# A change to a kernel

A Trainium2 kernel in Tile. Each change is traced through the code before it is run; then its result is given, and at the end why.

## The inputs

The reference program's inputs, by name, type and shape:

~~~text
x: float32 [4, 256, 56, 56]
L0_conv_w1: float32 [32, 256]
L0_conv_b1: float32 [32]
L0_conv_w2: float32 [32, 256]
L0_conv_b2: float32 [32]
L0_conv_w3: float32 [256, 256]
L0_conv_b3: float32 [256]
L0_conv_wp: float32 [2, 2]
L0_conv_bp: float32 [2]
L0_conv_bn1_g: float32 [34]
L0_conv_bn1_b: float32 [34]
L0_conv_bn1_m: float32 [34]
L0_conv_bn1_v: float32 [34]
L0_conv_cw1: float32 [32, 34]
L0_conv_bn2_g: float32 [32]
L0_conv_bn2_b: float32 [32]
L0_conv_bn2_m: float32 [32]
L0_conv_bn2_v: float32 [32]
L0_conv_cw2: float32 [32, 32]
L0_conv_cb2: float32 [32]
L1_attn_qkv_w: float32 [768, 256]
L1_attn_qkv_b: float32 [768]
L1_attn_proj_w: float32 [256, 256]
L1_attn_proj_b: float32 [256]
L1_ffn_attention_mask: float32 [8, 1, 1, 4096]
L1_ffn_wr: float32 [256, 1]
L1_ffn_br: float32 [1]
L1_ffn_w1: float32 [256, 1024]
L1_ffn_b1: float32 [1024]
L1_ffn_w2: float32 [1024, 256]
L1_ffn_b2: float32 [256]
~~~

## The kernel

This version passes the check below. Parts that the changes do not touch are left out, as marked.

~~~python
from contextlib import ExitStack
import concourse.bass as bass
import concourse.tile as tile
from concourse import mybir
from concourse._compat import with_exitstack
F32 = mybir.dt.float32
BF16 = mybir.dt.bfloat16
F32R = mybir.dt.float32r
AF = mybir.ActivationFunctionType
ALU = mybir.AluOpType
AX = mybir.AxisListType
PSUM = bass.MemoryType.PSUM
DRAM = bass.MemoryType.DRAM
P = 128
NB = 4
C = 256
H = W = 56
HW = H * W
KS = 7
PAD = 3
KK = KS * KS
WP = W + 2 * PAD
REL = 32
SH = 8
BN_EPS = GN_EPS = 1e-5
LN_EPS = 1e-5
NH = 8
DH = 32
SCALE = DH**-0.5
CSHIFT = 5.0
FF = 4 * C
TOPK = int(0.5 * HW) - 1
# ... lines 33 to 42 stand in the diff
COL = {name: i for i, name in enumerate(COLS)}
def view(t, offset, dims):
    return bass.AP(t.tensor, t.offset + offset, [list(t.ap[0])] + [list(d) for d in dims])
def bn_affine(nc, pool, par, n, eps, tag):
    s = pool.tile([n, 1], F32, tag=f"{tag}s", name=f"{tag}s")
    nc.scalar.activation(s, par[:, 3:4], AF.Sqrt, bias=eps)
    nc.vector.reciprocal(s, s)
    nc.vector.tensor_tensor(s, s, par[:, 0:1], ALU.mult)
    t = pool.tile([n, 1], F32, tag=f"{tag}t", name=f"{tag}t")
# ... lines 52 to 315 stand in the diff
        nc.tensor.matmul(p[:, 0, :n], mean_w, src[:, c], start=c == 0, stop=c == 1)
    xc = pool.tile([P, 2, width], F32, tag="ln_xc", name=f"ln_xc_{at}")
    nc.vector.tensor_tensor(
        xc[:, :, :n], src, p[:, 0:1, :n].to_broadcast([P, 2, n]), ALU.subtract
    )
    nc.scalar.activation(dst, xc[:, :, :n], AF.Square)
    for c in range(2):
        nc.tensor.matmul(p[:, 1, :n], mean_w, dst[:, c], start=c == 0, stop=c == 1)
    rs = pool.tile([P, 1, width], F32, tag="ln_rs", name=f"ln_rs_{at}")
    nc.scalar.activation(rs[:, 0, :n], p[:, 1, :n], AF.Sqrt, bias=eps)
    nc.vector.reciprocal(rs[:, 0, :n], rs[:, 0, :n])
# ... lines 327 to 335 stand in the diff
    const = ctx.enter_context(tc.tile_pool(name="attn_const", bufs=1))
    tp = ctx.enter_context(tc.tile_pool(name="t", bufs=1))
    lnp = ctx.enter_context(tc.tile_pool(name="attn_ln", bufs=3))
    kp = ctx.enter_context(tc.tile_pool(name="kphi", bufs=2))
    qp = ctx.enter_context(tc.tile_pool(name="q", bufs=1))
    smp = ctx.enter_context(tc.tile_pool(name="attn_small", bufs=2))
    sqp = ctx.enter_context(tc.tile_pool(name="sq", bufs=3))
    outp = ctx.enter_context(tc.tile_pool(name="attn_out", bufs=2))
    mm = ctx.enter_context(tc.tile_pool(name="attn_mm", bufs=1, space=PSUM))
    ftp = ctx.enter_context(tc.tile_pool(name="attn_ft", bufs=2, space=PSUM))
    accp = ctx.enter_context(tc.tile_pool(name="attn_acc", bufs=1, space=PSUM))
    HR = DH // 2
    par = const.tile([P, len(COLS)], F32, name="apar")
    nc.sync.dma_start(par, d["par"])
    col = lambda name: par[:, COL[name] : COL[name] + 1]
    ident = const.tile([P, P], F32, name="aident")
    nc.sync.dma_start(ident, d["ident"])
    wkv = const.tile([P, 2, 2, 2 * P], F32, name="wkv")
    nc.sync.dma_start(wkv, d["kv_wT"].rearrange("(c p) g o -> p c g o", p=P))
    wq = const.tile([P, 2, C], F32, name="wq")
    nc.sync.dma_start(wq, d["q_wT"].rearrange("(c p) o -> p c o", p=P))
    wo = const.tile([P, 2, C], F32, name="wo")
    nc.sync.dma_start(wo, d["proj_wT"].rearrange("(c p) o -> p c o", p=P))
    kvb = const.tile([P, 2, 2, P], F32, name="kvb")
    nc.sync.dma_start(kvb, d["kv_b"].to_broadcast([P, 2, 2, P]))
    nc.vector.tensor_scalar(kvb[:, :, 0], kvb[:, :, 0], SCALE, None, ALU.mult)
    eps = const.tile([P, 1], F32, name="aeps")
    nc.vector.memset(eps, LN_EPS)
# ... lines 364 to 368 left out
    with tc.tile_pool(name="attn_load", bufs=1) as lp:
        for i, (dst, name, n) in enumerate(
            ((psel, "pair_sum", 8), (psel16, "pair_sum16", 2), (hbc, "head_bc", 4))
        ):
            x = lp.tile([P, n, P], F32, name=f"al{i}")
            nc.sync.dma_start(x, d[name].rearrange("n p o -> p n o"))
            nc.vector.tensor_copy(dst, x)
    bd = [[const.tile([P, P], F32, name=f"bd{i}_{g}") for i in range(3)] for g in range(2)]
# ... lines 377 to 382 left out
    for b in range(NB):
        xn = tp.tile([P, 2, HW], F32, tag="xn", name=f"xn{b}")
        for m in range(NT):
            mn = min(P, HW - m * P)
            f = slice(m * P, m * P + mn)
            at = f"{b}_{m}"
            if m % 4 == 0:
                n = min(4 * P, HW - m * P)
                t = lnp.tile([P, 2, 4 * P], F32, tag="t", name=f"t_{at}", bufs=2)
                nc.sync.dma_start(
                    t[:, :, :n], xs[b, :, m * P : m * P + n].rearrange("(c p) f -> p c f", p=P)
                )
            p = mm.tile([P, 2, P], F32, tag="mm", name=f"tt_{at}")
            for c in range(2):
                nc.tensor.transpose(p[:mn, c], t[:, c, m % 4 * P : m % 4 * P + mn], ident)
            st = lnp.tile([P, 6], F32, tag="st", name=f"st_{at}")
            nc.vector.bn_stats(st[:mn], p[:mn].rearrange("p c f -> p (c f)"))
            mv = lnp.tile([P, 2], F32, tag="mv", name=f"mv_{at}")
            nc.vector.bn_aggr(mv[:mn], st[:mn])
            rs = lnp.tile([P, 1], F32, tag="rs", name=f"rs_{at}")
            nc.scalar.activation(rs[:mn], mv[:mn, 1:2], AF.Sqrt, bias=eps[:mn])
            nc.vector.reciprocal(rs[:mn], rs[:mn])
            xt = lnp.tile([P, 2, P], F32, tag="xt", name=f"xt_{at}")
            nc.vector.tensor_scalar(
                xt[:mn], p[:mn], mv[:mn, 0:1], rs[:mn], ALU.subtract, ALU.mult
            )
            p = mm.tile([P, 2, P], F32, tag="mm", name=f"tx_{at}")
            for c in range(2):
                nc.tensor.transpose(p[:, c, :mn], xt[:mn, c], ident[:mn, :mn])
            nc.scalar.activation(xn[:, :, f], p[:, :, :mn], AF.Copy)
        oT = tp.tile([P, 2, HW], F32, tag="oT", name=f"oT{b}")
        for g in range(2):
            bg = f"{b}_{g}"
            acc = accp.tile([P, 2, 512], F32, tag="T", name=f"T_{bg}")
            GO = 512 - DH - 1
            for m in range(NT):
                mn = min(P, HW - m * P)
                f = slice(m * P, m * P + mn)
                at = f"{bg}_{m}"
                p = mm.tile([P, 2, P], F32, tag="mm", name=f"kv_{at}")
                for c in range(2):
                    nc.tensor.matmul(
                        p[:mn].rearrange("p c f -> p (c f)"), xn[:, c, f], wkv[:, c, g],
# ... lines 426 to 430 left out
                nc.vector.scalar_tensor_tensor(
                    phi[:mn, :, :DH], p[:mn, 0].rearrange("p (h i) -> p h i", i=DH), SCALE,
                    kvb[:mn, g, 0].rearrange("p (h i) -> p h i", i=DH), ALU.mult, ALU.add,
                )
                nc.vector.tensor_tensor(v[:mn], p[:mn, 1], kvb[:mn, g, 1], ALU.add)
                nc.gpsimd.tensor_copy(phi[:mn, :, K0 : K0 + DH], phi[:mn, :, :DH])
                for eng, h0, h1 in ((nc.vector, 0, 3), (nc.gpsimd, 3, 4)):
                    e = phi[:mn, h0:h1]
                    eng.tensor_tensor(
                        view(e, KR, [[NF, h1 - h0], [DH, 17], [1, DH]]),
                        view(e, 0, [[NF, h1 - h0], [0, 17], [1, DH]]),
                        view(e, 0, [[NF, h1 - h0], [1, 17], [1, DH]]),
                        ALU.mult,
                    )
                for i, (o, n) in enumerate(((K0, NA), (K0 + NA, NBF))):
                    for h in range(4):
                        r = slice(h * DH, (h + 1) * DH)
                        nc.tensor.matmul(
                            acc[r, i, :n], v[:mn, r], phi[:mn, h, o : o + n],
                            start=m == 0, stop=i == 1 and m == NT - 1,
                        )
                for h in range(4):
                    r = slice(h * DH, (h + 1) * DH)
                    nc.tensor.matmul(
                        acc[r, 0, GO:], phi[:mn, h, :DH], phi[:mn, h, K0 : K0 + DH + 1],
                        start=False, stop=m == NT - 1,
                    )
            lo = smp.tile([P, 2 * DH], F32, tag="lo", name=f"lo_{bg}")
# ... lines 459 to 495 left out
            p = mm.tile([P, 4, P], F32, tag="mm", name=f"tm_{bg}")
# ... lines 497 to 500 left out
            p = mm.tile([P, P], F32, tag="mm", name=f"tl_{bg}")
# ... lines 502 to 512 left out
                p = mm.tile([P, CH], F32, tag="mm", name=f"pq_{at}")
# ... lines 514 to 525 left out
                p = mm.tile([P, CH], F32, tag="mm", name=f"py_{at}")
# ... lines 527 to 568 left out
            ahead = squares(*steps[0])
            for i_step, (q, j) in enumerate(steps):
# ... lines 571 to 573 left out
                if i_step + 1 < len(steps):
                    ahead = squares(*steps[i_step + 1])
# ... lines 576 to 586 left out
                pr = mm.tile([P, CH], F32, tag="mm", name=f"pr_{at}")
# ... lines 588 to 603 left out
                p = mm.tile([P, CH], F32, tag="mm", name=f"po_{b}_{q}_{c}")
# ... lines 605 to 614 left out
def ffn_layer(ctx: ExitStack, tc: tile.TileContext, d, ts: bass.AP, out: bass.AP):
    nc = tc.nc
    const = ctx.enter_context(tc.tile_pool(name="ffn_const", bufs=1))
    tp = ctx.enter_context(tc.tile_pool(name="ft", bufs=2))
    up = ctx.enter_context(tc.tile_pool(name="u", bufs=2))
    rp = ctx.enter_context(tc.tile_pool(name="rank", bufs=2))
    lnp = ctx.enter_context(tc.tile_pool(name="ffn_ln", bufs=2))
    hp = ctx.enter_context(tc.tile_pool(name="h", bufs=2))
    cp = ctx.enter_context(tc.tile_pool(name="cmp", bufs=4))
    mm = ctx.enter_context(tc.tile_pool(name="ffn_mm", bufs=2, space=PSUM))
    ps1 = ctx.enter_context(tc.tile_pool(name="ffn_ps1", bufs=2, space=PSUM))
    ps2 = ctx.enter_context(tc.tile_pool(name="ffn_ps2", bufs=1, space=PSUM))
    par = const.tile([P, len(COLS)], F32, name="fpar")
    nc.sync.dma_start(par, d["par"])
    col = lambda name: par[:, COL[name] : COL[name] + 1]
    w1 = const.tile([P, 2, FF], F32, name="fw1")
    nc.sync.dma_start(w1, d["ffn_w1"].rearrange("(c p) o -> p c o", p=P))
    w2 = const.tile([P, FF // P, C], F32, name="fw2")
    nc.sync.dma_start(w2, d["ffn_w2"].rearrange("(c p) o -> p c o", p=P))
    ident = const.tile([P, P], F32, name="fident")
    nc.sync.dma_start(ident, d["ident"])
# ... lines 636 to 638 left out
    nc.vector.memset(mean_w, 1.0 / C)
    eps = const.tile([P, 1], F32, name="feps")
    nc.vector.memset(eps, LN_EPS)
# ... lines 642 to 644 left out
    for c in range(2):
        nc.vector.tensor_copy(wr[:, c], col(f"wr_{c}").to_broadcast([P, P]))
    full = HW // P
    for b in range(NB):
        t = tp.tile([P, 2, HW], F32, tag="t", name=f"ft{b}")
        u = up.tile([P, 2, HW], F32, tag="u", name=f"u{b}")
        wrow = rp.tile([P, HW], F32, tag="wrow", name=f"wrow{b}")
        for q in range(NCH):
            f = slice(q * CH, (q + 1) * CH)
            nc.sync.dma_start(t[:, :, f], ts[b, :, f].rearrange("(c p) f -> p c f", p=P))
        for q in range(NCH):
            f = slice(q * CH, (q + 1) * CH)
            at = f"f{b}_{q}"
            layer_norm(nc, mm, lnp, mean_w, eps, t[:, :, f], u[:, :, f], CH, CH, at)
# ... lines 659 to 661 left out
            nc.scalar.activation(wrow[:, f], p[:, :CH], AF.Identity, bias=col("br"))
            nc.gpsimd.tensor_tensor(t[:, :, f], t[:, :, f], u[:, :, f], ALU.add)
        wcol = rp.tile([P, NT], F32, tag="wcol", name=f"wcol{b}")
        for m in range(0, full, 8):
            e = min(full, m + 8)
            diag = rp.tile([P, 8, P], F32, tag="diag", name=f"diag{b}_{m}", bufs=1)
            nc.vector.tensor_tensor(
                diag[:, : e - m], wrow[:, m * P : e * P].rearrange("p (t f) -> p t f", f=P),
                ident.unsqueeze(1).to_broadcast([P, e - m, P]), ALU.mult,
            )
            nc.vector.tensor_reduce(wcol[:, m:e], diag[:, : e - m], AX.X, ALU.add)
        if full < NT:
            n = HW - full * P
            last = rp.tile([P, 8, P], F32, tag="diag", name=f"last{b}", bufs=1)
            nc.vector.tensor_tensor(
                last[:n, 0, :n], wrow[:n, full * P :], ident[:n, :n], ALU.mult
            )
            nc.vector.tensor_reduce(wcol[:n, full:], last[:n, 0, :n], AX.X, ALU.add)
        for q in range(NCH):
            f0, f1 = q * CH, (q + 1) * CH
            at = f"{b}_{q}"
            pr = ps1.tile([P, 512], F32, tag="ps1", name=f"pr_{at}")
            for m in range(NT):
                m0 = m * P
                mn = min(P, HW - m0)
                before = cp.tile([P, CH], BF16, tag="cmp", name=f"cmp_{at}_{m}")
# ... lines 688 to 697 left out
                if a < z:
                    eq = cp.tile([P, P], BF16, tag="eq", name=f"eq_{at}_{m}")
                    nc.vector.scalar_tensor_tensor(
                        eq[:mn, : z - a], wrow[:mn, a:z], wj, later[:mn, a - m0 : z - m0],
                        ALU.is_le, ALU.mult,
# ... lines 703 to 707 left out
                nc.tensor.matmul(
                    pr[:, :CH], ones[:mn], before[:mn], start=m == 0, stop=m == NT - 1
                )
            mw = cp.tile([P, CH], F32, tag="mw", name=f"mw_{at}", bufs=2)
            nc.vector.scalar_tensor_tensor(
                mw, pr[:, :CH], float(TOPK), wrow[:, f0:f1], ALU.is_lt, ALU.mult
            )
            h = hp.tile([P, FF // P, CH], F32, tag="h", name=f"h_{at}")
            for k in range(0, FF // P, 2):
                p = mm.tile([P, 2, 512], F32, tag="mm", name=f"ph_{at}_{k}")
                for i in range(2):
                    for c in range(2):
                        nc.tensor.matmul(
                            p[:, i, :CH], w1[:, c, (k + i) * P : (k + i + 1) * P],
                            u[:, c, f0:f1], start=c == 0, stop=c == 1,
                        )
                    nc.scalar.activation(
                        h[:, k + i], p[:, i, :CH], AF.Gelu_apprx_tanh, bias=col(f"fb1_{k + i}")
# ... lines 726 to 728 left out
            for c in range(2):
                for k in range(FF // P):
                    nc.tensor.matmul(
                        p[:, c, :CH], w2[:, k, c * P : (c + 1) * P], h[:, k],
                        start=k == 0, stop=k == FF // P - 1,
                    )
                nc.vector.scalar_tensor_tensor(
                    y[:, c], p[:, c, :CH], col(f"fb2_{c}"), mw, ALU.add, ALU.mult
                )
            nc.vector.tensor_tensor(y, y, t[:, :, f0:f1], ALU.add)
            nc.sync.dma_start(out[b, :, f0:f1].rearrange("(c p) f -> p c f", p=P), y)
def tile_hybrid(tc: tile.TileContext, d, out: bass.AP):
    with tc.tile_pool(name="scratch", bufs=1, space=DRAM) as dram:
        xs = dram.tile([NB, C, HW], F32, name="xs")
        ts = dram.tile([NB, C, HW], F32, name="ts")
        conv_layer(tc, d, xs)
        attn_layer(tc, d, xs, ts)
        ffn_layer(tc, d, ts, out)
def layouts(inputs):
    import numpy as np
    f = lambda k: np.asarray(inputs[k])
    c = lambda k: f(f"L0_conv_{k}")
    rep = lambda a: np.tile(a, NB)
    cols = {}
# ... lines 753 to 763 stand in the diff
    halves("fb1", f("L1_ffn_b1"), 8)
    halves("fb2", f("L1_ffn_b2"))
    cols["br"] = np.tile(f("L1_ffn_br"), P)
    halves("wr", f("L1_ffn_wr")[:, 0])
    def diag(w):
        out = np.zeros((P, P), np.float32)
        for n in range(NB):
            out[n * REL : (n + 1) * REL, n * REL : (n + 1) * REL] = w.T
        return out
# ... lines 773 to 778 stand in the diff
    head_sum = (i[:, None] // DH == np.arange(DH)[None, :] // (DH // 4)).astype(np.float32)
    head_bc = np.stack(
        [(i[:, None] == DH * q + 8 * (i[None, :] // DH)).astype(np.float32) for q in range(4)]
    )
    def pair_sums():
        s = np.zeros((2, 4, 2, 2, DH, 4, DH), np.float32)
        for e in range(2):
            for r in range(DH // 2):
                for a in range(DH):
                    s[e, r // 4, :, e, a, r % 4, a] = 1
                    s[e, r // 4, :, e, (a + r) % DH, r % 4, a] = 1
        return s.reshape(8, P, P)
    def pair_sums16():
        s = np.zeros((2, 2, 2, DH, 2, 2, DH), np.float32)
        for t in range(2):
            for e in range(2):
                for a in range(DH):
                    s[t, :, e, a, t, e, a] = 1
                    s[t, :, e, (a + DH // 2) % DH, t, e, a] = 1
        return s.reshape(2, P, P)
    g = np.arange(P) // (C // 32)
    cw1 = c("cw1")
    return {
        "x": f("x").reshape(NB, C, HW),
        "par": np.stack([cols[k] for k in COLS], axis=1),
        "par_pos": np.repeat(
            np.stack([c(f"bn1_{k}")[REL:] for k in "gbmv"], axis=1), KK, axis=0
        ),
        "ident": np.eye(P, dtype=np.float32),
        "gavg": (g[:, None] == g[None, :]).astype(np.float32) / np.float32(C // 32),
        "later": (np.arange(P)[None, :] > np.arange(P)[:, None]).astype(np.float32),
        "loc": np.stack(
            [
                np.broadcast_to(reflected(W)[None, :], (WP, WP)),
                np.broadcast_to(reflected(H)[:, None], (WP, WP)),
            ]
# ... lines 815 to 825 stand in the diff
        "q_wT": f("L1_attn_qkv_w")[:C].T,
        "pair_sum": pair_sums(),
        "pair_sum16": pair_sums16(),
        "head_sum": head_sum,
        "head_bc": head_bc,
        "proj_wT": f("L1_attn_proj_w").T,
        "ffn_w1": f("L1_ffn_w1"),
        "ffn_w2": f("L1_ffn_w2"),
    }
def kernel(**inputs):
    import numpy as np
    import concourse.bacc as bacc
    from concourse.bass_utils import run_bass_kernel_spmd
    nc = bacc.Bacc("TRN2", target_bir_lowering=False, num_devices=1)
    arrays, d = {}, {}
    for name, a in layouts(inputs).items():
        a = np.ascontiguousarray(a)
        arrays[f"in_{name}"] = a
        d[name] = nc.dram_tensor(
            f"in_{name}", a.shape, mybir.dt.from_np(a.dtype), kind="ExternalInput"
        ).ap()
    out = nc.dram_tensor("out", (NB, C, HW), F32, kind="ExternalOutput").ap()
# ... lines 848 to 850 left out
    return r.results[0]["out"].reshape(NB, C, H, W)
~~~

## The check

Each version is built for the chip and then run in the instruction-level simulator with its race detector on. The run must end, and the outputs must be finite and agree with the reference within bounds. A version can fail by a data race, a semaphore race, a deadlock, NaN or inf, wrong values, a read of memory that it has not written, or a refusal by the build. The simulator fills memory that was never written with NaN and refuses most reads of bytes that still belong to an earlier tile. Tile gives a tile its slot at its first write; tiles of one tag take their slots in the order in which the code first writes them, while other ready work may be reordered; a deadlock over slots is found when the kernel is built.

## Change 1, to the kernel above

~~~diff
--- before.py
+++ after.py
@@ -33,10 +33,14 @@
 CH = 8 * W
 NCH = HW // CH
 NT = (HW + P - 1) // P
+UR = 4
+UF = UR * W
+NU = H // UR
+NR = 2 * KS
 COLS = (
     [f"bn1_{k}" for k in "gbmv"]
     + [f"bn2_{k}" for k in "gbmv"]
-    + ["b1", "b2", "cb2", "b3_0", "b3_1", "q_0", "q_1", "k_0", "k_1", "pb_0", "pb_1"]
+    + ["b12", "cb2", "b3_0", "b3_1", "q_0", "q_1", "k_0", "k_1", "pb_0", "pb_1"]
     + [f"fb1_{i}" for i in range(8)]
     + ["fb2_0", "fb2_1", "br", "wr_0", "wr_1"]
 )
@@ -52,264 +56,330 @@
     nc.vector.tensor_tensor(t, s, par[:, 2:3], ALU.mult)
     nc.vector.tensor_tensor(t, par[:, 1:2], t, ALU.subtract)
     return s, t
+def split(nc, h, l, x):
+    nc.vector.tensor_copy(h, x)
+    nc.gpsimd.tensor_tensor(l, x, h.bitcast(F32), ALU.subtract)
 @with_exitstack
 def conv_layer(ctx: ExitStack, tc: tile.TileContext, d, xs: bass.AP):
     nc = tc.nc
     x = d["x"]
     const = ctx.enter_context(tc.tile_pool(name="conv_const", bufs=1))
     dram = ctx.enter_context(tc.tile_pool(name="conv_dram", bufs=1, space=DRAM))
-    x3d = dram.tile([P, SH, H, WP], F32, name="x3d")
+    RW = SH * WP
+    x3d = [dram.tile([WP, REL, RW], F32, name=f"x3d{n}") for n in range(NB)]
+    a1d = [dram.tile([REL, HW], F32, name=f"a1d{n}") for n in range(NB)]
+    a2d = [dram.tile([REL, WP * WP], F32, name=f"a2d{n}") for n in range(NB)]
     ppd = dram.tile([2, WP, WP], F32, name="ppd")
-    posd = dram.tile([2, KK, HW], F32, name="posd")
+    phl = dram.tile([2, 2, KS, KS, HW], F32, name="phl")
+    posd = dram.tile([NU, REL, NR, UF], F32, name="posd")
     par = const.tile([P, len(COLS)], F32, name="par")
     nc.sync.dma_start(par, d["par"])
     pposs = const.tile([2 * KK, 4], F32, name="pposs")
     nc.scalar.dma_start(pposs, d["par_pos"])
-    ident = const.tile([P, P], F32, name="ident")
-    nc.scalar.dma_start(ident, d["ident"])
     gavg = const.tile([P, P], F32, name="gavg")
     nc.scalar.dma_start(gavg, d["gavg"])
-    w12 = const.tile([P, 2, 2, REL], F32, name="w12")
-    nc.scalar.dma_start(w12[:, 0], d["w1T"].rearrange("(c p) o -> p c o", p=P))
-    nc.scalar.dma_start(w12[:, 1], d["w2T"].rearrange("(c p) o -> p c o", p=P))
+    w12 = const.tile([P, 2, 2 * REL], F32, name="w12")
+    nc.scalar.dma_start(w12, d["w12T"].rearrange("(c p) o -> p c o", p=P))
     w3 = const.tile([P, 2, C], F32, name="w3")
     nc.scalar.dma_start(w3, d["w3T"].rearrange("(c p) o -> p c o", p=P))
     cw1 = const.tile([P, P], F32, name="cw1")
     nc.scalar.dma_start(cw1, d["cw1_diag"])
-    cw1p = const.tile([2, P], F32, name="cw1p")
-    nc.scalar.dma_start(cw1p, d["cw1_pos"])
     cw2 = const.tile([P, P], F32, name="cw2")
     nc.scalar.dma_start(cw2, d["cw2_diag"])
+    stk = const.tile([P, 2, REL], F32, name="stk")
+    nc.scalar.dma_start(stk, d["stack"])
     eps = const.tile([P, 1], F32, name="eps")
     nc.vector.memset(eps, GN_EPS)
+    cw1p = const.tile([P, P], F32R, name="cw1p")
     col = lambda name: par[:, COL[name] : COL[name] + 1]
-    a1 = const.tile([P, HW], F32, name="a1")
-    a2 = const.tile([P, WP, WP], F32, name="a2")
+    s1, t1 = bn_affine(nc, const, par[:, 0:4], P, eps, "bn1")
+    s2, t2 = bn_affine(nc, const, par[:, 4:8], P, eps, "bn2")
+    sh = const.tile([P, 1], F32, name="sh")
+    nc.vector.tensor_tensor(sh, s1, col("b12"), ALU.mult)
+    nc.vector.tensor_tensor(sh[:REL], sh[:REL], t1[:REL], ALU.add)
     with ExitStack() as pre:
-        xp = pre.enter_context(tc.tile_pool(name="x", bufs=NB))
-        sp = pre.enter_context(tc.tile_pool(name="pre_small", bufs=2))
-        stp = pre.enter_context(tc.tile_pool(name="stag", bufs=2))
-        ps = pre.enter_context(tc.tile_pool(name="pre_psum", bufs=4, space=PSUM))
-        pss = pre.enter_context(tc.tile_pool(name="pre_psum_small", bufs=2, space=PSUM))
-        xn = []
-        for n in range(NB):
-            t = xp.tile([P, 2, HW], F32, tag="x", name=f"x{n}")
-            for c in range(2):
-                eng = nc.sync if c == 0 else nc.scalar
-                eng.dma_start(t[:, c], x[n, c * P : (c + 1) * P])
-            xn.append(t)
-        s1, t1 = bn_affine(nc, const, par[:, 0:4], P, eps, "bn1")
-        s2, t2 = bn_affine(nc, const, par[:, 4:8], P, eps, "bn2")
-        sh1 = const.tile([P, 1], F32, name="sh1")
-        nc.vector.tensor_scalar(sh1, s1, col("b1"), t1, ALU.mult, ALU.add)
-        sh2 = const.tile([P, 1], F32, name="sh2")
-        nc.vector.tensor_scalar(sh2, s1, col("b2"), None, ALU.mult)
-        with tc.tile_pool(name="pos", bufs=1) as pp:
-            wp = pp.tile([2, 2], F32, name="wp")
-            nc.sync.dma_start(wp, d["wpT"])
-            bp = pp.tile([2, 1], F32, name="bp")
-            nc.sync.dma_start(bp, d["bp"])
-            ppf = ppd.rearrange("j h w -> j (h w)")
-            for i in range(0, WP * WP, CH):
-                n = min(CH, WP * WP - i)
-                loc = pp.tile([2, CH], F32, tag="loc", name=f"loc{i}", bufs=3)
-                nc.sync.dma_start(loc[:, :n], d["loc"][:, i : i + n])
-                pst = pss.tile([P, CH], F32, tag="small", name=f"pst{i}")
-                nc.tensor.matmul(pst[:2, :n], wp, loc[:, :n], start=True, stop=True)
-                pt = pp.tile([2, CH], F32, tag="pt", name=f"pt{i}", bufs=3)
-                nc.scalar.activation(pt[:, :n], pst[:2, :n], AF.Identity, bias=bp)
-                nc.sync.dma_start(ppf[:, i : i + n], pt[:, :n])
-            cen = pp.tile([2 * KK, H, W], F32, name="cen")
-            shf = pp.tile([2 * KK, H, W], F32, name="shf")
+        pp = pre.enter_context(tc.tile_pool(name="pos", bufs=1))
+        pss = pre.enter_context(tc.tile_pool(name="pos_psum", bufs=2, space=PSUM))
+        wp = pp.tile([2, 2], F32, name="wp")
+        nc.sync.dma_start(wp, d["wpT"])
+        bp = pp.tile([2, 1], F32, name="bp")
+        nc.sync.dma_start(bp, d["bp"])
+        wpos = pp.tile([P, P], F32, name="wpos")
+        nc.sync.dma_start(wpos, d["cw1_pos"])
+        part = pp.tile([P, 2], F32, name="part")
+        nc.sync.dma_start(part, d["part"])
+        wh = pp.tile([P, P], F32R, name="wh")
+        wl = pp.tile([P, P], F32R, name="wl")
+        split(nc, wh, wl, wpos)
+        wt = pp.tile([P, P], F32, name="wt")
+        nc.vector.tensor_scalar(wt, wh.bitcast(F32), part[:, 0:1], None, ALU.mult)
+        nc.vector.scalar_tensor_tensor(
+            cw1p, wl.bitcast(F32), part[:, 1:2], wt, ALU.mult, ALU.add
+        )
+        ppf = ppd.rearrange("j h w -> j (h w)")
+        for i in range(0, WP * WP, CH):
+            n = min(CH, WP * WP - i)
+            loc = pp.tile([2, CH], F32, tag="loc", name=f"loc{i}", bufs=3)
+            nc.sync.dma_start(loc[:, :n], d["loc"][:, i : i + n])
+            pst = pss.tile([P, CH], F32, tag="small", name=f"pst{i}")
+            nc.tensor.matmul(pst[:2, :n], wp, loc[:, :n], start=True, stop=True)
+            pt = pp.tile([2, CH], F32, tag="pt", name=f"pt{i}", bufs=3)
+            nc.scalar.activation(pt[:, :n], pst[:2, :n], AF.Identity, bias=bp)
+            nc.sync.dma_start(ppf[:, i : i + n], pt[:, :n])
+        cen = pp.tile([2 * KK, H, W], F32, name="cen")
+        shf = pp.tile([2 * KK, H, W], F32, name="shf")
+        for j in range(2):
+            nc.sync.dma_start(
+                cen[j * KK : (j + 1) * KK],
+                ppd[j, PAD : PAD + H, PAD : PAD + W].unsqueeze(0).to_broadcast([KK, H, W]),
+            )
+            for ki in range(KS):
+                src = ppd[j, ki : ki + H, 0:W]
+                r = j * KK + ki * KS
+                nc.scalar.dma_start(
+                    shf[r : r + KS],
+                    bass.AP(src.tensor, src.offset, [[1, KS], [WP, H], [1, W]]),
+                )
+        sp1, tp1 = bn_affine(nc, const, pposs, 2 * KK, eps[: 2 * KK], "bnp")
+        nc.vector.tensor_tensor(cen, cen, shf, ALU.subtract)
+        nc.scalar.activation(cen, cen, AF.Relu, bias=tp1, scale=sp1)
+        ph = pp.tile([2 * KK, HW], F32R, name="ph")
+        pl = pp.tile([2 * KK, HW], F32R, name="pl")
+        split(nc, ph, pl, cen.rearrange("p h w -> p (h w)"))
+        for i, t in enumerate((ph, pl)):
+            nc.sync.dma_start(phl[i].rearrange("j a b f -> (j a b) f"), t.bitcast(F32))
+        for g in range(4):
             for j in range(2):
-                nc.sync.dma_start(
-                    cen[j * KK : (j + 1) * KK],
-                    ppd[j, PAD : PAD + H, PAD : PAD + W].unsqueeze(0).to_broadcast([KK, H, W]),
-                )
-                for ki in range(KS):
-                    src = ppd[j, ki : ki + H, 0:W]
-                    r = j * KK + ki * KS
-                    nc.scalar.dma_start(
-                        shf[r : r + KS],
-                        bass.AP(src.tensor, src.offset, [[1, KS], [WP, H], [1, W]]),
-                    )
-            sp1, tp1 = bn_affine(nc, const, pposs, 2 * KK, eps[: 2 * KK], "bnp")
-            nc.vector.tensor_tensor(cen, cen, shf, ALU.subtract)
-            nc.scalar.activation(cen, cen, AF.Relu, bias=tp1, scale=sp1)
-            nc.sync.dma_start(
-                posd.rearrange("j k f -> (j k) f"), cen.rearrange("p h w -> p (h w)")
-            )
-        for n in range(NB):
-            mv = sp.tile([P, 2, 2], F32, tag="mv", name=f"mv{n}")
-            for c in range(2):
-                st = sp.tile([P, NCH, 6], F32, tag="st", name=f"st{n}_{c}")
-                for q in range(NCH):
-                    nc.vector.bn_stats(st[:, q], xn[n][:, c, q * CH : (q + 1) * CH])
-                nc.vector.bn_aggr(mv[:, c], st.rearrange("p q s -> p (q s)"))
-            pm = pss.tile([P, CH], F32, tag="small", name=f"pm{n}")
-            nc.tensor.matmul(pm[:, 0:2], gavg, mv[:, :, 0], start=True, stop=True)
-            gm = sp.tile([P, 2], F32, tag="gm", name=f"gm{n}")
-            nc.vector.tensor_copy(gm, pm[:, 0:2])
-            dv = sp.tile([P, 2], F32, tag="dv", name=f"dv{n}")
-            nc.vector.tensor_tensor(dv, mv[:, :, 0], gm, ALU.subtract)
-            nc.vector.tensor_tensor(dv, dv, dv, ALU.mult)
-            nc.vector.tensor_tensor(dv, dv, mv[:, :, 1], ALU.add)
-            pv = pss.tile([P, CH], F32, tag="small", name=f"pv{n}")
-            nc.tensor.matmul(pv[:, 0:2], gavg, dv, start=True, stop=True)
-            rs = sp.tile([P, 2], F32, tag="rs", name=f"rs{n}")
-            nc.scalar.activation(rs, pv[:, 0:2], AF.Sqrt, bias=eps)
-            nc.vector.reciprocal(rs, rs)
-            for c in range(2):
-                nc.vector.tensor_scalar(
-                    xn[n][:, c], xn[n][:, c], gm[:, c : c + 1], rs[:, c : c + 1],
-                    ALU.subtract, ALU.mult,
-                )
-        for q in range(NCH):
-            f = slice(q * CH, (q + 1) * CH)
-            for i in range(2):
-                pt = ps.tile([P, 512], F32, tag="ps", name=f"px{i}_{q}")
-                for n in range(NB):
-                    for c in range(2):
-                        nc.tensor.matmul(
-                            pt[n * REL : (n + 1) * REL, :CH], w12[:, i, c], xn[n][:, c, f],
-                            start=c == 0, stop=c == 1,
+                for t in range(4):
+                    for half in range(2):
+                        eng = nc.sync if half else nc.scalar
+                        eng.dma_start(
+                            posd[:, g * 8 + j * 4 + t, half * KS : (half + 1) * KS]
+                            .rearrange("u r f -> r u f"),
+                            phl[t % 2, j, :, 3 * half + g].rearrange("r (u f) -> r u f", f=UF),
                         )
-                if i == 0:
-                    nc.scalar.activation(a1[:, f], pt[:, :CH], AF.Identity, bias=sh1, scale=s1)
-                else:
-                    nc.scalar.activation(
-                        a2[:, PAD + 8 * q : PAD + 8 * q + 8, PAD : PAD + W],
-                        pt[:, :CH].rearrange("p (h w) -> p h w", w=W),
-                        AF.Identity, bias=sh2, scale=s1,
-                    )
-            stag = stp.tile([P, NB * 2, 8, WP], F32, tag="stag", name=f"stag{q}")
-            for n in range(NB):
-                for g in range(2):
-                    pt = ps.tile([P, 512], F32, tag="ps", name=f"p3_{q}_{n}_{g}")
-                    for c in range(2):
-                        nc.tensor.matmul(
-                            pt[:, :CH], w3[:, c, g * P : (g + 1) * P], xn[n][:, c, f],
-                            start=c == 0, stop=c == 1,
-                        )
-                    nc.vector.tensor_scalar(
-                        stag[:, n * 2 + g, :, PAD : PAD + W],
-                        pt[:, :CH].rearrange("p (h w) -> p h w", w=W),
-                        col(f"b3_{g}"), None, ALU.add,
-                    )
-            rows = stag.rearrange("p a h w -> p (a h) w")
-            for i in range(PAD):
-                for to, of in ((i, 2 * PAD - i), (WP - 1 - i, WP - 1 - 2 * PAD + i)):
-                    nc.gpsimd.tensor_copy(rows[:, :, to : to + 1], rows[:, :, of : of + 1])
-            for n in range(NB):
-                for g in range(2):
-                    nc.sync.dma_start(
-                        x3d[n * REL : (n + 1) * REL, 4 * g : 4 * g + 4, 8 * q : 8 * q + 8]
-                        .rearrange("l s h w -> s l (h w)"),
-                        stag[:, n * 2 + g].rearrange("p h w -> p (h w)"),
-                    )
-        for i in range(PAD):
-            for to, of in ((i, 2 * PAD - i), (WP - 1 - i, WP - 1 - 2 * PAD + i)):
-                nc.gpsimd.tensor_copy(
-                    a2[:, PAD : PAD + H, to : to + 1], a2[:, PAD : PAD + H, of : of + 1]
-                )
-        for i in range(PAD):
-            for to, of in ((i, 2 * PAD - i), (WP - 1 - i, WP - 1 - 2 * PAD + i)):
-                nc.gpsimd.tensor_copy(a2[:, to], a2[:, of])
-    RB = 4
-    RS = 2
-    FS = RS * W
-    KF = KS * FS
-    x_nat = x.rearrange("n (l s) f -> (n l) s f", s=SH)
-    xs_nat = xs.rearrange("n (l s) f -> (n l) s f", s=SH)
-    x3p = ctx.enter_context(tc.tile_pool(name="x3", bufs=2))
-    xrp = ctx.enter_context(tc.tile_pool(name="xr", bufs=2))
+    xp = ctx.enter_context(tc.tile_pool(name="x", bufs=1))
+    sp = ctx.enter_context(tc.tile_pool(name="pre_small", bufs=2))
+    stp = ctx.enter_context(tc.tile_pool(name="stag", bufs=2))
+    winp = ctx.enter_context(tc.tile_pool(name="window", bufs=2))
+    yp = ctx.enter_context(tc.tile_pool(name="y", bufs=2))
     lp = ctx.enter_context(tc.tile_pool(name="logits", bufs=2))
-    yp = ctx.enter_context(tc.tile_pool(name="y", bufs=2))
-    prp = ctx.enter_context(tc.tile_pool(name="prod", bufs=4))
+    prp = ctx.enter_context(tc.tile_pool(name="prod", bufs=3))
     smp = ctx.enter_context(tc.tile_pool(name="soft", bufs=2))
     mm = ctx.enter_context(tc.tile_pool(name="mm", bufs=2, space=PSUM))
     accp = ctx.enter_context(tc.tile_pool(name="acc", bufs=2, space=PSUM))
-    for b in range(H // RB):
-        r0 = b * RB
-        x3 = x3p.tile([P, SH, RB + 2 * PAD, WP], F32, tag="x3", name=f"x3_{b}")
-        lo, hi = max(r0 - PAD, 0), min(r0 + RB + PAD, H)
-        nc.sync.dma_start(x3[:, :, lo - r0 + PAD : hi - r0 + PAD], x3d[:, :, lo:hi])
-        for r in [*range(r0 - PAD, 0), *range(H, r0 + RB + PAD)]:
-            of = -r if r < 0 else 2 * (H - 1) - r
-            nc.sync.dma_start(x3[:, :, r - r0 + PAD], x3d[:, :, of])
-        xr = xrp.tile([P, SH, RB * W], F32, tag="xr", name=f"xr_{b}")
-        nc.sync.dma_start(xr, x_nat[:, :, r0 * W : (r0 + RB) * W])
-        for s in range(RB // RS):
-            rr = r0 + s * RS
-            at = f"{b}_{s}"
-            lg = lp.tile([P, KK, FS], F32, tag="lg", name=f"lg_{at}")
-            lgf = lg.rearrange("p k f -> p (k f)")
-            pos = lp.tile([2, KK, FS], F32, tag="pos", name=f"pos_{at}")
-            nc.sync.dma_start(pos, posd[:, :, rr * W : rr * W + FS])
-            posf = pos.rearrange("j k f -> j (k f)")
+    def edges(rows):
+        for i in range(PAD):
+            for to, of in ((i, 2 * PAD - i), (WP - 1 - i, WP - 1 - 2 * PAD + i)):
+                nc.gpsimd.tensor_copy(rows[..., to : to + 1], rows[..., of : of + 1])
+    def padded_rows(q):
+        yield PAD + 8 * q, 0, 8
+        if q == 0:
+            for i in range(PAD):
+                yield i, PAD - i, 1
+        if q == NCH - 1:
+            for i in range(PAD):
+                yield WP - 1 - i, 7 - PAD + i, 1
+    def prelude(n):
+        xn = xp.tile([P, 2, HW], F32, tag="x", name=f"x{n}")
+        for c in range(2):
+            eng = nc.sync if c == 0 else nc.scalar
+            eng.dma_start(xn[:, c], x[n, c * P : (c + 1) * P])
+        mv = sp.tile([P, 2, 2], F32, tag="mv", name=f"mv{n}")
+        for c in range(2):
+            st = sp.tile([P, NCH, 6], F32, tag="st", name=f"st{n}_{c}")
+            for q in range(NCH):
+                nc.vector.bn_stats(st[:, q], xn[:, c, q * CH : (q + 1) * CH])
+            nc.vector.bn_aggr(mv[:, c], st.rearrange("p q s -> p (q s)"))
+        pm = mm.tile([P, CH], F32, tag="p1", name=f"pm{n}")
+        nc.tensor.matmul(pm[:, 0:2], gavg, mv[:, :, 0], start=True, stop=True)
+        gm = sp.tile([P, 2], F32, tag="gm", name=f"gm{n}")
+        nc.vector.tensor_copy(gm, pm[:, 0:2])
+        dv = sp.tile([P, 2], F32, tag="dv", name=f"dv{n}")
+        nc.vector.tensor_tensor(dv, mv[:, :, 0], gm, ALU.subtract)
+        nc.vector.tensor_tensor(dv, dv, dv, ALU.mult)
+        nc.vector.tensor_tensor(dv, dv, mv[:, :, 1], ALU.add)
+        pv = mm.tile([P, CH], F32, tag="p1", name=f"pv{n}")
+        nc.tensor.matmul(pv[:, 0:2], gavg, dv, start=True, stop=True)
+        rs = sp.tile([P, 2], F32, tag="rs", name=f"rs{n}")
+        nc.scalar.activation(rs, pv[:, 0:2], AF.Sqrt, bias=eps)
+        nc.vector.reciprocal(rs, rs)
+        for c in range(2):
+            nc.vector.tensor_scalar(
+                xn[:, c], xn[:, c], gm[:, c : c + 1], rs[:, c : c + 1],
+                ALU.subtract, ALU.mult,
+            )
+        for q in range(NCH):
+            f = slice(q * CH, (q + 1) * CH)
+            pt = mm.tile([P, CH], F32, tag="p1", name=f"px{n}_{q}")
+            for c in range(2):
+                nc.tensor.matmul(
+                    pt[: 2 * REL], w12[:, c], xn[:, c, f], start=c == 0, stop=c == 1
+                )
+            sa = stp.tile([2 * REL, 8, WP], F32, tag="sa", name=f"sa{n}_{q}")
+            nc.scalar.activation(
+                sa[:, :, PAD : PAD + W], pt[: 2 * REL].rearrange("p (h w) -> p h w", w=W),
+                AF.Identity, bias=sh[: 2 * REL], scale=s1[: 2 * REL],
+            )
+            edges(sa[REL:])
+            nc.sync.dma_start(
+                a1d[n][:, f].rearrange("l (h w) -> l h w", w=W), sa[:REL, :, PAD : PAD + W]
+            )
+            for to, of, k in padded_rows(q):
+                nc.sync.dma_start(
+                    a2d[n][:, to * WP : (to + k) * WP],
+                    sa[REL:, of : of + k].rearrange("l h w -> l (h w)"),
+                )
+            for g in range(2):
+                pt = mm.tile([P, CH], F32, tag="p2", name=f"p3_{n}_{q}_{g}")
+                for c in range(2):
+                    nc.tensor.matmul(
+                        pt, w3[:, c, g * P : (g + 1) * P], xn[:, c, f],
+                        start=c == 0, stop=c == 1,
+                    )
+                stag = stp.tile([P, 8, WP], F32, tag="stag", name=f"stag{n}_{q}_{g}")
+                nc.scalar.activation(
+                    stag[:, :, PAD : PAD + W], pt.rearrange("p (h w) -> p h w", w=W),
+                    AF.Identity, bias=col(f"b3_{g}"),
+                )
+                edges(stag)
+                for to, of, k in padded_rows(q):
+                    nc.sync.dma_start(
+                        x3d[n][to : to + k, g * REL // 2 : (g + 1) * REL // 2]
+                        .rearrange("r l (s w) -> (l s) r w", w=WP),
+                        stag[:, of : of + k],
+                    )
+    x_nat = x.rearrange("n (l s) f -> n l s f", s=SH)
+    xs_nat = xs.rearrange("n (l s) f -> n l s f", s=SH)
+    def shifted(src, offset, count):
+        return bass.AP(src.tensor, src.offset + offset, [[1, 4], [src.ap[0][0], REL], [1, count]])
+    def logits(n, u):
+        at = f"{n}_{u}"
+        f = slice(u * UF, (u + 1) * UF)
+        r0 = u * UR
+        a1 = winp.tile([P, UF], F32, tag="a1", name=f"a1_{at}")
+        nc.sync.dma_start(a1, a1d[n][:, f].unsqueeze(0).to_broadcast([4, REL, UF]))
+        na = (UR + KS - 1) * WP
+        a2 = winp.tile([P, na], F32, tag="a2", name=f"a2_{at}")
+        nc.sync.dma_start(a2[:, : na - PAD], shifted(a2d[n], r0 * WP, na - PAD))
+        pos = winp.tile([P, 4 * UF], F32R, tag="pos", name=f"pos_{at}")
+        src = posd[u]
+        nc.scalar.dma_start(
+            pos[:96].bitcast(F32),
+            bass.AP(src.tensor, src.offset, [[4 * UF, 3], [NR * UF, REL], [1, 4 * UF]]),
+        )
+        nc.scalar.dma_start(
+            pos[96:, : 2 * UF].bitcast(F32),
+            bass.AP(src.tensor, src.offset + 12 * UF, [[NR * UF, REL], [1, 2 * UF]]),
+        )
+        y1 = yp.tile([P, NR, UF], F32, tag="y1", name=f"y1_{at}")
+        for half in range(2):
+            h7 = slice(half * KS, (half + 1) * KS)
+            nc.vector.tensor_tensor(
+                y1[:, h7].rearrange("p k (h w) -> p k h w", w=W),
+                view(a1, 0, [[0, KS], [W, UR], [1, W]]),
+                view(a2, 3 * half, [[WP, KS], [WP, UR], [1, W]]),
+                ALU.subtract,
+            )
+            nc.scalar.activation(y1[:, h7], y1[:, h7], AF.Relu)
+        lg = lp.tile([P, NR, UF], F32, tag="lg", name=f"lg_{at}")
+        y1f, lgf = y1.rearrange("p k f -> p (k f)"), lg.rearrange("p k f -> p (k f)")
+        def first(i):
+            c = slice(i * CH, (i + 1) * CH)
+            p1 = mm.tile([P, CH], F32, tag="p1", name=f"p1_{at}_{i}")
+            nc.tensor.matmul(p1, cw1, y1f[:, c], start=True, stop=False)
+            r = slice(i // 2 * REL, (i // 2 + 1) * REL)
+            o = i % 2 * CH
+            nc.tensor.matmul(p1, cw1p[r], pos[r, o : o + CH], start=False, stop=True)
+            y2 = yp.tile([P, CH], F32, tag="y2", name=f"y2_{at}_{i}")
+            nc.scalar.activation(y2, p1, AF.Relu, bias=t2, scale=s2)
+            return y2
+        n2 = NR * UF // CH
+        ahead = first(0)
+        for i in range(n2):
+            y2, ahead = ahead, first(i + 1) if i + 1 < n2 else None
+            p2 = mm.tile([P, CH], F32, tag="p2", name=f"p2_{at}_{i}")
+            nc.tensor.matmul(p2, cw2, y2, start=True, stop=True)
+            nc.scalar.activation(
+                lgf[:, i * CH : (i + 1) * CH], p2, AF.Identity, bias=col("cb2")
+            )
+        mx = smp.tile([P, UF], F32, tag="mx", name=f"mx_{at}")
+        nc.vector.tensor_reduce(mx, lg.rearrange("p k f -> p f k"), AX.X, ALU.max)
+        mxd = dram.tile([REL, 4, UF], F32, tag="mxd", name=f"mxd_{at}", bufs=3)
+        nc.sync.dma_start(mxd.rearrange("l g f -> g l f"), mx)
+        mg = smp.tile([P, 4, UF], F32, tag="mg", name=f"mg_{at}")
+        nc.sync.dma_start(mg, mxd.unsqueeze(0).to_broadcast([4, REL, 4, UF]))
+        return lg, mg
+    def sums(n, u, lg, mg):
+        at = f"{n}_{u}"
+        r0 = u * UR
+        nx = UR + KS - 1
+        x3 = winp.tile([P, nx, RW], F32, tag="x3", name=f"x3_{at}")
+        for g in range(4):
+            nc.sync.dma_start(
+                x3[g * REL : (g + 1) * REL, :, : RW - g],
+                x3d[n][r0 : r0 + nx, :, g:].rearrange("r l f -> l r f"),
+            )
+        xr = smp.tile([P, SH, W], F32, tag="xr", name=f"xr_{at}")
+        for c in range(UR):
+            nc.scalar.dma_start(
+                xr[c * REL : (c + 1) * REL], x_nat[n, :, :, (r0 + c) * W : (r0 + c + 1) * W]
+            )
+        m = smp.tile([P, UF], F32, tag="m", name=f"m_{at}")
+        nc.vector.tensor_reduce(m, mg.rearrange("p g f -> p f g"), AX.X, ALU.max)
+        nc.vector.tensor_tensor(lg, lg, view(m, 0, [[0, NR], [1, UF]]), ALU.subtract)
+        lgf = lg.rearrange("p k f -> p (k f)")
+        nc.scalar.activation(lgf, lgf, AF.Exp)
+        rs = accp.tile([P, UF], F32, tag="rs", name=f"rs_{at}", bufs=1)
+        for r in range(NR):
+            j = r % 4
+            nc.tensor.matmul(
+                rs[j * REL : (j + 1) * REL], stk[:, r // KS], lg[:, r],
+                start=r < 4, stop=r + 4 >= NR,
+            )
+        rp = smp.tile([P, UF], F32, tag="rp", name=f"rp_{at}")
+        nc.scalar.activation(rp, rs, AF.Copy)
+        acc = accp.tile([P, 512], F32, tag="acc", name=f"acc_{at}", bufs=1)
+        for half in range(2):
             for ki in range(KS):
-                y1 = yp.tile([P, KF], F32, tag="y1", name=f"y1_{at}_{ki}")
+                r = half * KS + ki
+                pr = prp.tile([P, UR, SH, W], F32, tag="pr", name=f"pr_{at}_{r}")
                 nc.vector.tensor_tensor(
-                    y1.rearrange("p (k h w) -> p k h w", k=KS, h=RS),
-                    view(a1, rr * W, [[0, KS], [W, RS], [1, W]]),
-                    view(a2, (rr + ki) * WP, [[1, KS], [WP, RS], [1, W]]),
-                    ALU.subtract,
-                )
-                nc.scalar.activation(y1, y1, AF.Relu)
-                p1 = mm.tile([P, 2, 512], F32, tag="mm", name=f"p1_{at}_{ki}")
-                hf = KF // 2
-                for i in range(2):
-                    f = slice(i * hf, (i + 1) * hf)
-                    nc.tensor.matmul(p1[:, i, :hf], cw1, y1[:, f], start=True, stop=False)
-                    fp = slice(ki * KF + i * hf, ki * KF + (i + 1) * hf)
-                    nc.tensor.matmul(p1[:, i, :hf], cw1p, posf[:, fp], start=False, stop=True)
-                y2 = yp.tile([P, KF], F32, tag="y2", name=f"y2_{at}_{ki}")
-                nc.scalar.activation(
-                    y2.rearrange("p (i f) -> p i f", i=2), p1[:, :, :hf], AF.Relu,
-                    bias=t2, scale=s2,
-                )
-                p2 = mm.tile([P, 2, 512], F32, tag="mm", name=f"p2_{at}_{ki}")
-                for i in range(2):
+                    pr,
+                    view(x3, ki * RW + 3 * half, [[RW, UR], [WP, SH], [1, W]]),
+                    view(lg, r * UF, [[W, UR], [0, SH], [1, W]]),
+                    ALU.mult,
+                )
+                for c in range(UR):
                     nc.tensor.matmul(
-                        p2[:, i, :hf], cw2, y2[:, i * hf : (i + 1) * hf], start=True, stop=True
-                    )
-                nc.scalar.activation(
-                    lgf[:, ki * KF : (ki + 1) * KF].rearrange("p (i f) -> p i f", i=2),
-                    p2[:, :, :hf], AF.Identity, bias=col("cb2"),
-                )
-            mx = smp.tile([P, FS], F32, tag="mx", name=f"mx_{at}")
-            nc.vector.tensor_reduce(mx, lg.rearrange("p k f -> p f k"), AX.X, ALU.max)
-            nc.vector.tensor_tensor(lg, lg, view(mx, 0, [[0, KK], [1, FS]]), ALU.subtract)
-            nc.scalar.activation(lgf, lgf, AF.Exp)
-            rz = smp.tile([P, FS], F32, tag="rz", name=f"rz_{at}")
-            nc.vector.tensor_reduce(rz, lg.rearrange("p k f -> p f k"), AX.X, ALU.add)
-            nc.vector.reciprocal(rz, rz)
-            acc = accp.tile([P, 2, 512], F32, tag="acc", name=f"acc_{at}")
-            for k in range(KK):
-                ki, kj = divmod(k, KS)
-                pr = prp.tile([P, SH * FS], F32, tag="pr", name=f"pr_{at}_{k}")
-                nc.vector.tensor_tensor(
-                    pr.rearrange("p (s h w) -> p s h w", s=SH, h=RS),
-                    x3[:, :, s * RS + ki : s * RS + ki + RS, kj : kj + W],
-                    view(lg, k * FS, [[0, SH], [W, RS], [1, W]]),
-                    ALU.mult,
-                )
-                for g in range(2):
-                    nc.tensor.matmul(
-                        acc[:, g, : 4 * FS], ident, pr[:, g * 4 * FS : (g + 1) * 4 * FS],
-                        start=k == 0, stop=k == KK - 1,
-                    )
-            at_s = slice(s * FS, (s + 1) * FS)
-            o = smp.tile([P, SH, FS], F32, tag="o", name=f"o_{at}")
-            for g in range(2):
-                nc.vector.tensor_tensor(
-                    o[:, 4 * g : 4 * g + 4],
-                    acc[:, g, : 4 * FS].rearrange("p (s f) -> p s f", s=4),
-                    view(rz, 0, [[0, 4], [1, FS]]),
-                    ALU.mult,
-                )
-            nc.gpsimd.tensor_tensor(xr[:, :, at_s], xr[:, :, at_s], o, ALU.add)
-        nc.scalar.dma_start(xs_nat[:, :, r0 * W : (r0 + RB) * W], xr)
+                        acc[c * REL : (c + 1) * REL, : SH * W], stk[:, half],
+                        pr[:, c].rearrange("p s w -> p (s w)"),
+                        start=r == 0, stop=r == NR - 1,
+                    )
+        rz = accp.tile([P, UF], F32, tag="rs", name=f"rz_{at}", bufs=1)
+        for c in range(UR):
+            nc.tensor.matmul(
+                rz[c * REL : (c + 1) * REL, :W], stk[:, 0], rp[:, c * W : (c + 1) * W],
+                start=True, stop=True,
+            )
+        rc = smp.tile([P, W], F32, tag="rc", name=f"rc_{at}")
+        nc.vector.reciprocal(rc, rz[:, :W])
+        o = smp.tile([P, SH, W], F32, tag="o", name=f"o_{at}")
+        nc.vector.tensor_tensor(
+            o, acc[:, : SH * W].rearrange("p (s w) -> p s w", w=W), view(rc, 0, [[0, SH], [1, W]]),
+            ALU.mult,
+        )
+        nc.gpsimd.tensor_tensor(o, o, xr, ALU.add)
+        for c in range(UR):
+            nc.scalar.dma_start(
+                xs_nat[n, :, :, (r0 + c) * W : (r0 + c + 1) * W], o[c * REL : (c + 1) * REL]
+            )
+    for n in range(NB):
+        prelude(n)
+        ahead = logits(n, 0)
+        for u in range(NU):
+            now, ahead = ahead, logits(n, u + 1) if u + 1 < NU else None
+            sums(n, u, *now)
 def layer_norm(nc, ps, pool, mean_w, eps, src, dst, n, width, at):
     p = ps.tile([P, 2, 512], F32, tag="mm", name=f"ln_p_{at}")
     for c in range(2):
@@ -327,9 +397,6 @@
     nc.vector.tensor_tensor(
         dst, xc[:, :, :n], rs[:, :, :n].to_broadcast([P, 2, n]), ALU.mult
     )
-def split(nc, h, l, x):
-    nc.vector.tensor_copy(h, x)
-    nc.gpsimd.tensor_tensor(l, x, h.bitcast(F32), ALU.subtract)
 @with_exitstack
 def attn_layer(ctx: ExitStack, tc: tile.TileContext, d, xs: bass.AP, ts: bass.AP):
     nc = tc.nc
@@ -753,11 +820,12 @@
     for k in "gbmv":
         cols[f"bn1_{k}"] = rep(c(f"bn1_{k}")[:REL])
         cols[f"bn2_{k}"] = rep(c(f"bn2_{k}"))
-    cols["b1"], cols["b2"], cols["cb2"] = rep(c("b1")), rep(c("b2")), rep(c("cb2"))
+    cols["b12"] = np.tile(np.concatenate([c("b1"), c("b2")]), 2)
+    cols["cb2"] = rep(c("cb2"))
     def halves(name, a, n=2):
         for i in range(n):
             cols[f"{name}_{i}"] = a[i * P : (i + 1) * P]
-    halves("b3", c("b3").reshape(REL, SH).T.reshape(-1))
+    halves("b3", c("b3"))
     halves("q", f("L1_attn_qkv_b")[:C])
     halves("k", f("L1_attn_qkv_b")[C : 2 * C])
     halves("pb", f("L1_attn_proj_b"))
@@ -773,6 +841,11 @@
     def reflected(n):
         lin = np.linspace(-1.0, 1.0, n, dtype=np.float32)
         return np.pad(lin, PAD, mode="reflect")
+    cw1_pos = np.zeros((4, 2, 4, 4, REL), np.float32)
+    for n in range(4):
+        cw1_pos[n, :, :, n] = c("cw1")[:, REL:].T[:, None]
+    stack = np.stack([np.stack([np.eye(REL, dtype=np.float32)] * 4)] * 2, axis=2)
+    stack[0, :, 1] = 0
     kvb = f("L1_attn_qkv_b")[C:].reshape(2, 2, P)
     kvw = f("L1_attn_qkv_w")[C:].reshape(2, 2, P, C)
     i = np.arange(P)
@@ -815,11 +888,12 @@
         ).reshape(2, WP * WP),
         "wpT": c("wp").T,
         "bp": c("bp")[:, None],
-        "w1T": c("w1").T,
-        "w2T": c("w2").T,
-        "w3T": c("w3").reshape(REL, SH, C).transpose(1, 0, 2).reshape(C, C).T,
+        "w12T": np.concatenate([c("w1"), c("w2")]).T,
+        "w3T": c("w3").T,
         "cw1_diag": diag(cw1[:, :REL]),
-        "cw1_pos": np.tile(cw1[:, REL:].T, (1, NB)),
+        "cw1_pos": np.tile(cw1_pos.reshape(REL, P), (4, 1)),
+        "part": np.stack([i // 2 % 2 == 0, i // 2 % 2 == 1], axis=1).astype(np.float32),
+        "stack": stack.reshape(P, 2, REL),
         "cw2_diag": diag(c("cw2")),
         "kv_b": np.stack([kvb[s, g] for g in range(2) for s in (0, 1)]).reshape(1, 2, 2, P),
         "kv_wT": kvw.transpose(3, 1, 0, 2).reshape(C, 2, 2 * P),
~~~

### Trace

1. Hunks in order.
 - Constants: UR=4, UF=224, NU=14, NR=14. `b1`,`b2` become `b12`.
 - `split` moves above `conv_layer`.
 - `conv_layer` rewritten: DRAM tiles `x3d[n]`, `a1d[n]`, `a2d[n]`, `phl`, `posd`, `mxd`; F32R tiles `cw1p`, `pos`; PSUM tags `p1`, `p2` (2 bufs each), `rs`, `acc` (1 each).
 - Old position of `split` deleted.
 - `layouts`: `b12`, natural `b3`, `cw1_pos`, `stack`, `w12T`, `w3T`, `part`.

2. Names. `col("b1")` and `col("b2")` occur only in removed lines; `sh` uses `b12` = [b1,b2,b1,b2]. Partitions 0..31 get s1*b1+t1 and 32..63 get s1*b2, matching the old `sh1` and `sh2`. `split` is module level before both users. `i` in `part` is the earlier `np.arange(P)`, and the `i` inside `halves` is local to it.

3. Space. Main-phase bytes per partition: x 25088; sa+stag 7936; window 2*(896+2480+3584+19840)=53600; y 28672; logits 25088; prod 21504; soft 20160; constants about 5.5 KB. That is near 188,000 against about 212,900. PSUM takes 4+1+1=6 banks. The `pre` pools are closed before these open.

4. Reflection. Does each padded cell have a writer? Columns 0,1,2 copy 6,5,4 and 61,60,59 copy 55,56,57. For q=0 rows 0,1,2 take chunk rows 3,2,1; q=6 puts chunk rows 4,5,6 (data rows 52,53,54) into padded rows 61,60,59. Middle q writes 3+8q..10+8q. All 62 rows are written. `edges(sa[REL:])` leaves the margins of rows 0..31 unset, but `sa[:REL, :, PAD : PAD + W]` is all that leaves those partitions.

5. Shifted reads of `a2`. The load fills columns 0..616 in each of four groups shifted by g. The farthest vector read is 3+6*62+3*62+55=616, the last one loaded. In DRAM, u=13, g=3 ends at 52*62+3+616=3843, the last of 3844 elements.

6. `x3`. Group g fills `: RW - g`, at least 493 columns per row. The farthest column is 3+7*62+55=492. Rows run ki+c up to 9 of 10; DRAM rows end at 62. The store groups `(l s)` with strides 496 and 62, and 8*62=496, so it is one dimension; channels g*128.. meet l=g*16.., agreeing with natural `w3T` and `b3`.

7. Position terms. `posd` row g*8+j*4+t holds hi/lo part t%2 of tap (ki, 3*half+g), and `shf` puts kj innermost, as `phl` does. `part` selects wh for t=0,1 and wl for t=2,3, so the four products add to the full one. `cw1_pos[n, :, :, n]` takes a [2,1,32] value into [2,4,32], steering group n to columns 32n... Chunks: i=0 uses rows 0..31 columns 0..447; i=3 rows 32..63 columns 448..895; i=6 rows 96..127 columns 0..447. The second load writes exactly `pos[96:, : 2 * UF]`; the unwritten tail is never read.

8. Are these matmul operands legal? `cw1p[r]` and `pos[r]` start at the same partition, 0/32/64/96, which the Trainium skill's TensorE page allows as row tile positions. `cw1p` is produced by a VectorE write in F32R. `pos` is filled by an HWDGE copy under `.bitcast(F32)`, avoiding a casting DMA; its values were already rounded by `split`. Whether a builder check demands an F32R-typed producer directly is something the Trainium skill does not say. This stays the open point.

9. Could the full-array matmul and the 32-row one collide in `p1`'s bank? Both run on TensorE, whose matmuls start and complete in program order, and the full one uses every row group, including the later tile's. The old K=2 accumulation after a K=128 matmul had that shape too. The next 32-row matmul targets the other `p1` slot after another full matmul.

10. Tap duplication. Half 0 gives kj 0..3, half 1 gives 3..6; kj=3 appears twice. `stack[0, :, 1] = 0` drops group 0 of half 1, and both `rs` and `acc` use that stack by half. The duplicate in the maximum is harmless.

11. Accumulation in shared banks. `rs` quadrant j: r=j starts, r=10..13 stops. `acc` quadrant c: start at r=0, stop at r=13. The PSUM page makes a start clear one bank × the quadrants written, so interleaved quadrants stay independent. `rz` reuses tag `rs` after `rp` copies it out; it sums the four partial quadrants with the unmasked `stk[:, 0]`, giving each row c its denominator at partitions 32c+l. `xr` and the output store use the same layout.

12. Max exchange. `mx` at (g,l) goes to `mxd[l,g]`, then returns as all four g values for each l on every group. The shape pair [4,32,224] against [128,224] resembles the old `stag` store. The DRAM access patterns keep the tile's tensor, so Tile orders the store before the load.

13. Slots. Is there a cycle with `logits(u+1)` ahead of `sums(u)`? `lg`, `mg`, `a1`, `a2`, `pos`: two slots, u and u+1; u+2 is first written after `sums(u)` in code. `y2` and `p1`: chunk i+1 is produced before `p2_i`, two slots. `x3`, `rs`, `acc` are opened inside `sums` and retired there. `x{n+1}` waits only for `prelude(n)` readers. No wait points back.

14. Engines. GpSimd touches only SBUF. VectorE ops with two SBUF inputs start both at partition 0, and those with PSUM have one PSUM input. `dst` columns are at most 448.

15. Weighing. No race, unwritten read, slot cycle or wrong index was found. The riskiest access is the F32R read of `pos`; its bytes are closed by the two `pos` DMAs and the rounding in `split`, leaving a possible builder refusal as the chief doubt. The forecast is that the version passes.

Verdict before the run: it passes the check (chance of passing: 73 in 100).

### Result

The version passed the check.

## Why change 1 passed

A near version produced NaN or inf:

~~~text
NonfiniteError: a2d0_72 has 192 nan elements, 0.24193548387096775%
~~~

From that version to this one:

~~~diff
--- before.py
+++ after.py
@@ -69,5 +69,5 @@
     x3d = [dram.tile([WP, REL, RW], F32, name=f"x3d{n}") for n in range(NB)]
     a1d = [dram.tile([REL, HW], F32, name=f"a1d{n}") for n in range(NB)]
-    a2d = [dram.tile([REL, WP * WP + PAD], F32, name=f"a2d{n}") for n in range(NB)]
+    a2d = [dram.tile([REL, WP * WP], F32, name=f"a2d{n}") for n in range(NB)]
     ppd = dram.tile([2, WP, WP], F32, name="ppd")
     phl = dram.tile([2, 2, KS, KS, HW], F32, name="phl")
@@ -262,5 +262,5 @@
         na = (UR + KS - 1) * WP
         a2 = winp.tile([P, na], F32, tag="a2", name=f"a2_{at}")
-        nc.sync.dma_start(a2, shifted(a2d[n], r0 * WP, na))
+        nc.sync.dma_start(a2[:, : na - PAD], shifted(a2d[n], r0 * WP, na - PAD))
         pos = winp.tile([P, 4 * UF], F32R, tag="pos", name=f"pos_{at}")
         src = posd[u]
~~~

The tightest place is the `a2` window load from `a2d[n]`. `shifted` starts group g at `r0 * WP + g`, so a load of na = 10*62 = 620 elements for u=13, g=3 would end at 52*62+3+620 = 3847, past the 62*62 = 3844 elements that `padded_rows` writes per row.

The near version padded the tile to `WP * WP + PAD` and loaded `na`. Its last three elements per row have no writer. In the last unit, groups 0 to 3 take 0+1+2+3 = 6 of them for each of 32 channels: 192 NaN, and 192/(128*620) is the printed 0.24193548%. The message names `a2d0_72`; that the load is n=0, u=13 is likely and fits both numbers.

Here `a2[:, : na - PAD]` loads 617 elements, so the last element read is 3224+3+616 = 3843, which is written. The subtraction reads no column beyond 3+6*62+3*62+55 = 616, the last one loaded. The deciding rule, memory never written holds NaN, comes from the check's description; that it is caught on the DMA's source comes from the message.

The trace in hindsight. The forecast was right. Step 5 decided it: its 616 and 3843 recount correctly, and they are the margin that the near version exceeded. Step 4 supplies the other half, that all 62 padded rows have a writer. 

Step 15 named the F32R read of `pos` as the riskiest access instead of the `a2` tail; the near version's run points to the latter. Step 8 left open whether a builder check demands an F32R-typed producer; the pass settles that this build accepts the bitcast DMA and the VectorE-written `cw1p`. The pass also settles step 13's slots for this build. Step 9's bank order across row tiles on a chip was not run.

To carry over. When a DRAM scratch tile is read through shifted, overlapping windows, compare the last window's last element at the largest shift with what the stores write, not with the tile's size, and check that compute stops within the shortened load.
